# A change to a kernel

A Trainium2 kernel in raw Bass. Each change is traced through the code before it is run; then its result is given, and at the end why.

## The inputs

From the reference program:

~~~python
kernel_name = 'mk_gnn_preln_d2_gnn_r32_42a811'
~~~

The reference program's inputs, by name, type and shape:

~~~text
x: float32 [3125, 256]
src: int32 [50000]
dst: int32 [50000]
edge_attr_64: float32 [50000, 64]
edge_type_64: int32 [50000]
L0_gnn_W1: float32 [320, 256]
L0_gnn_b1: float32 [256]
L0_gnn_W2: float32 [256, 256]
L0_gnn_b2: float32 [256]
L0_gnn_Wg: float32 [320, 256]
L0_gnn_bg: float32 [256]
L0_gnn_gamma: float32 [256]
L0_gnn_beta: float32 [256]
L1_gnn_query_emb: float32 [256]
L1_gnn_Wq: float32 [256, 256]
L1_gnn_bq: float32 [256]
L1_gnn_Wk: float32 [256, 256]
L1_gnn_bk: float32 [256]
L1_gnn_Wv: float32 [256, 256]
L1_gnn_bv: float32 [256]
L1_gnn_rel_w: float32 [64, 64]
L1_gnn_Wo: float32 [256, 256]
L1_gnn_bo: float32 [256]
L1_gnn_gamma: float32 [256]
L1_gnn_beta: float32 [256]
~~~

## The kernel

This version passes the check below. Parts that the changes do not touch are left out, as marked.

~~~python
import concourse.bass as bass
from concourse import mybir
from contextlib import ExitStack
NODES, EDGES, HID, EDGE_DIM, RELS, HEADS = 3125, 50000, 256, 64, 64, 4
P = 128
HEAD = HID // HEADS
CHUNK = 256
CHUNKS = -(-EDGES // CHUNK)
WINDOWS = -(-NODES // P)
WPAD = WINDOWS + WINDOWS % 2
BLOCKS = CHUNKS + WINDOWS - 1
HALF_C = CHUNKS // 2
HALF_B = BLOCKS // 2
NO_NODE = 4096
FAR = 8192.0
BIG = 1e30
EPS = 1e-5
SLOTS = 4
POOL_MEANS = 8
GROUPS = (0, 7, 13, 19, 25)
ON_POOL = GROUPS[-2]
TAIL_SLOTS = 4
MID_LAG = (0, 7)
MID = (0, 1) + tuple(range(4, WINDOWS + 1, 3))
SHARES = 64
HEADW = HEAD + 1
VALW = HEADS * HEADW
KVW = HID + VALW
BATCH = 10
BATCHES = BLOCKS // BATCH
ROWS = BATCH * HEADS
KEEP = 2 * BATCH
BROWS = 4
MSGS = 32
LATE = WINDOWS - 1
FIRST_COL = HEADS * (BATCH - 1)
# ... lines 37 to 43 stand in the diff
    ds = bass.ds
    edge_in_tab = nc.dram_tensor("edge_in_tab", (WPAD * P, 2 * HID), f32, kind="Internal").ap()
    kv_tab = nc.dram_tensor("kv_tab", (WINDOWS * P, KVW), f32, kind="Internal").ap()
    row_tab = nc.dram_tensor("row_tab", (BLOCKS, 2, 2 * CHUNK), bf16, kind="Internal").ap()
    step_tab = nc.dram_tensor("step_tab", (BLOCKS, HEADS, CHUNK + 1), f32, kind="Internal").ap()
    rows_tab = nc.dram_tensor("rows_tab", (2, P, WINDOWS * HID), f32, kind="Internal").ap()
    ctx = ExitStack()
    with ctx:
        def sem(name):
            return ctx.enter_context(nc.semaphore(name))
        def sems(name, n):
            return [sem(f"{name}{i}") for i in range(n)]
        def sb(where, name, shape, dt):
            return where.enter_context(nc.sbuf_tensor(name, shape, dt))
        xs = sb(ctx, "xs", [P, WPAD, HID], f32)
        hs = sb(ctx, "hs", [P, WPAD, HID], f32)
        ident = sb(ctx, "ident", [P, P], f32)
        iota_node = sb(ctx, "iota_node", [P, P], f32)
        iota_part = sb(ctx, "iota_part", [P, 1], f32)
        eps_col = sb(ctx, "eps_col", [P, 1], f32)
        one_col = sb(ctx, "one_col", [P, 1], f32)
        stats = sb(ctx, "stats", [P, WPAD, 6], f32)
        mean_var = sb(ctx, "mean_var", [P, WPAD, 2], f32)
        std = sb(ctx, "std", [P, WPAD], f32)
        rstd = sb(ctx, "rstd", [P, WPAD], f32)
        shift = sb(ctx, "shift", [P, WPAD], f32)
        src_col = sb(ctx, "src_col", [P, BLOCKS, 2], i32)
        rel_col = sb(ctx, "rel_col", [P, BLOCKS, 2], f32)
        slot_i = sb(ctx, "slot_i", [1, BLOCKS], i32)
        win_i = sb(ctx, "win_i", [1, BLOCKS], i32)
        ends_row = sb(ctx, "ends_row", [HEADS, 2, BLOCKS], f32)
        rel0_row = sb(ctx, "rel0_row", [HEADS, BATCHES], f32)
        ht_hi = sb(ctx, "ht_hi", [P, 2, 2, P], f32r)
        ht_lo = sb(ctx, "ht_lo", [P, 2, 2, P], f32r)
        share = sb(ctx, "share", [2 * SHARES, P], f32r)
        ln0_sb = sb(ctx, "ln0_sb", [P, 2, HID], f32)
        query_sb = sb(ctx, "query_sb", [P, 2], f32)
        l0 = ExitStack()
        with l0:
            gath = sb(l0, "gath", [P, SLOTS, 2, 2 * HID], f32)
            w_edge_hi = sb(l0, "w_edge_hi", [P, 2 * HID], f32r)
            w_edge_lo = sb(l0, "w_edge_lo", [P, 2 * HID], f32r)
            w2_hi = sb(l0, "w2_hi", [P, 2, HID], f32r)
            w2_lo = sb(l0, "w2_lo", [P, 2, HID], f32r)
            b2_rows = sb(l0, "b2_rows", [P, 2, HID], f32)
            ea_in = sb(l0, "ea_in", [P, SLOTS, CHUNK], f32)
            ea_parts = sb(l0, "ea_parts", [P, SLOTS, CHUNK], f32r)
# ... lines 91 to 105 left out
            src_chunk = sb(l0, "src_chunk", [P, CHUNKS, 2], i32)
# ... lines 107 to 128 left out
            msg = sb(l0, "msg", [P, MSGS, 2 * HID], f32)
        l1 = ExitStack()
        with l1:
# ... lines 132 to 147 left out
            with qt:
# ... lines 149 to 159 left out
                with a1:
                    kept_more = sb(a1, "kept_more", [P, KEEP - 12, 2 * KVW], f32)
                    hot_more = sb(a1, "hot_more", [P, 2, 2, CHUNK], f32r)
                    idx1 = sb(a1, "idx1", [P, 2, BATCH, 2], i32)
                    block_row = sb(a1, "block_row", [P, BROWS, 2, CHUNK], bf16)
# ... lines 165 to 190 left out
        def kept(slot, first, n):
            if slot < KEEP - 12:
                return kept_more[:, slot, :].rearrange("p (i f) -> p i f", i=2)[:, :, first:first + n]
            at = slot - (KEEP - 12)
            rows = (xs if at < 6 else hs)[:].rearrange("p w f -> p (w f)")
            return rows[:, (at % 6) * 2 * KVW:(at % 6 + 1) * 2 * KVW].rearrange("p (i f) -> p i f", i=2)[:, :, first:first + n]
# ... lines 197 to 200 left out
        m_row, through = ln0_sb, ends_row
        bank = [ctx.enter_context(nc.psum_tensor(f"bank{i}", [P, 512], f32)) for i in range(8)]
# ... lines 203 to 212 left out
        gath_in, ea_arrived = sems("gath_in", SLOTS), sems("ea_arrived", SLOTS)
        ea_hi_done, ea_lo_done, z_ready, relu_hi_done, relu_lo_done, gate_done, core_ready = (
            sem(n) for n in ("ea_hi_done", "ea_lo_done", "z_ready", "relu_hi_done", "relu_lo_done",
                             "gate_done", "core_ready"))
        gate_ready, gate_added, msg_done, msg_hi_done, msg_lo_done, dist_done, hot_done, sum_ready, sum_added = (
            sem(n) for n in ("gate_ready", "gate_added", "msg_done", "msg_hi_done", "msg_lo_done", "dist_done", "hot_done",
# ... lines 219 to 228 left out
        brow_in, kept_in = sems("brow_in", BROWS), sems("kept_in", BATCH)
# ... lines 230 to 250 left out
        def after(engine, signal, n):
            if not isinstance(n, int) or n > 0:
                engine.wait_ge(signal, n)
        def pipeline(engine, stages, count, body, straight=False):
# ... lines 255 to 278 left out
                        stage(u - lag)
        def node_phase_over(engine):
            for q in range(2):
                engine.wait_ge(kv_stored[q], 16 * ((WINDOWS + 1 - q) // 2))
        def mid_group(w):
            return max(n for n in range(len(MID) - 1) if MID[n] <= w)
        def norm_count(layer_norm, w):
            ends = [(end - 1 + lag, lag, which, n) for which, lag in ((1, MID_LAG[0]), (2, MID_LAG[1])) for n, end in enumerate(MID[1:])]
            order = [(which, n) for _, lag, which, n in sorted(ends, key=lambda e: (e[0], -e[1]))]
            return 2 + order.index((layer_norm, mid_group(w)))
        block = ctx.enter_context(nc.Block())
        @block.sync
        def _(sp):
            for kind, array in enumerate((src, dst, etype)):
                sp.dma_start(nat_i[:, kind, :, :], array[0:CHUNKS, :].rearrange("(g p) e -> p g e", g=2)).then_inc(nat_in, 16)
            with nc.allow_non_contiguous_dma(reason="one number a chunk"):
                sp.dma_start(ends_i[:, 2, :], dst[1:CHUNKS + 1, 0:1].rearrange("(g p) o -> p (g o)", g=2)).then_inc(nat_in, 16)
            sp.dma_start(xs[:], x.rearrange("(w p) f -> p w f", p=P)).then_inc(x_in, 16)
            sp.dma_start(w_node[:, :, 0:HID], w1[0:HID, :].rearrange("(c p) n -> p c n", p=P)).then_inc(w_in, 16)
            sp.dma_start(w_node[:, :, HID:], wg[0:HID, :].rearrange("(c p) n -> p c n", p=P)).then_inc(w_in, 16)
            sp.dma_start(b_cat_sb[:], b_cat.to_broadcast([P, 2 * HID])).then_inc(w_in, 16)
            for half in range(2):
                rows = slice(half * EDGE_DIM, (half + 1) * EDGE_DIM)
                sp.dma_start(w_edge[rows, 0:HID], w1[HID:HID + EDGE_DIM, :]).then_inc(w_in, 16)
                sp.dma_start(w_edge[rows, HID:], wg[HID:HID + EDGE_DIM, :]).then_inc(w_in, 16)
            sp.dma_start(w2_sb[:], w2.rearrange("(c p) n -> p c n", p=P)).then_inc(w_in, 16)
            for i in range(2):
                sp.dma_start(b2_rows[:, i, :], b2.to_broadcast([P, HID])).then_inc(w_in, 16)
            for i in range(2):
                sp.dma_start(ln0_sb[:, i, :], ln0[i:i + 1, :].to_broadcast([P, HID])).then_inc(lw_in, 16)
            sp.dma_start(query_sb[:], query_col).then_inc(lw_in, 16)
            sp.wait_ge(meta_ready, 1)
            for r in range(2):
                sp.dma_start(row_tab[r * HALF_B:(r + 1) * HALF_B, :, :].rearrange("b v e -> b (v e)"),
                             row_b[:, r, :, :, :].rearrange("p v k e -> p (v k e)")).then_inc(row_out, 16)
            sp.wait_ge(steps_known, 1)
            for r in range(2):
                for h in range(HEADS):
                    sp.dma_start(step_tab[r * HALF_B:(r + 1) * HALF_B, h, :], step_row[:, r, :]).then_inc(steps_out, 16)
            def store_rows(k, q):
                sp.wait_ge(row_ready, 2 * k + q + 1)
                sp.dma_start(edge_in_tab[ds((2 * k + q) * P, P), :], node_row[:, q, :]).then_inc(row_stored[q], 16)
# ... lines 321 to 327 stand in the diff
            chunks_and_blocks(sp, [(load_edges, 0, CHUNKS)])
            sp.wait_ge(sum_added, BLOCKS)
            sp.dma_start(wqkv_sb, wqkv.rearrange("(c p) n -> p c n", p=P)).then_inc(rel_in, 16)
            sp.dma_start(b_qkv_sb[:], b_qkv.to_broadcast([P, 3 * HID])).then_inc(rel_in, 16)
            for half in range(2):
                sp.dma_start(rel_sb[half * RELS:(half + 1) * RELS, :], rel).then_inc(rel_in, 16)
            sp.dma_start(beta1[:], ln1[1:2, :].to_broadcast([P, HID])).then_inc(beta1_in, 16)
            def store_keys_values(w):
                sp.wait_ge(k_done, w + 1)
                sp.wait_ge(v_done, w + 1)
                sp.dma_start(kv_tab[w * P:(w + 1) * P, :], qkv_row[:, w % 2, :]).then_inc(kv_stored[w % 2], 16)
            def save_rows(w):
                sp.wait_ge(h2_done, w + 1)
                sp.dma_start(rows_tab[1, :, w * HID:(w + 1) * HID], hs[:, w, :]).then_inc(rows_saved[1], 16)
                sp.wait_ge(beta1_added, w + 1)
                sp.dma_start(rows_tab[0, :, w * HID:(w + 1) * HID], xs[:, w, :]).then_inc(rows_saved[0], 16)
            chunks_and_blocks(sp, [(save_rows, 1, WINDOWS), (store_keys_values, 2, WINDOWS)])
            sp.wait_ge(row_out, 32)
            sp.wait_ge(steps_out, 2 * HEADS * 16)
            sp.wait_ge(consts, 2)
            def load_block_row(k, q):
                b = KEEP * k + q
                slot = q % BROWS
                after(sp, hot_t_done, b - BROWS + 1)
                for half in range(2):
                    sp.dma_start(block_row[half * RELS:(half + 1) * RELS, slot, :, :].rearrange("p k e -> p (k e)"),
                                 row_tab[ds(b, 1), half, :].to_broadcast([RELS, 2 * CHUNK])).then_inc(brow_in[slot], 16)
            def load_steps(k, q):
                if q % BATCH == 0:
                    g, half = 2 * k + q // BATCH, q // BATCH
                    after(sp, max_done, g - 1)
                    sp.dma_start(steps_in[0:ROWS, half, :], step_tab[ds(KEEP * k + q, BATCH), :, :].rearrange("b h e -> (b h) e")).then_inc(steps_arrived[half], 16)
            pipeline(sp, [(load_block_row, 0), (load_steps, 4)], BLOCKS, KEEP)
            sp.wait_ge(query_fetched, BLOCKS)
            sp.dma_start(hs_back[:].rearrange("p w f -> p (w f)"), rows_tab[1, :, 0:WINDOWS * HID]).then_inc(rows_back, 16)
            sp.dma_start(xs_back[:].rearrange("p w f -> p (w f)"), rows_tab[0, :, 0:WINDOWS * HID]).then_inc(rows_back, 16)
            sp.wait_ge(weighted_done, BLOCKS - KEEP + TAIL_SLOTS)
            sp.dma_start(b_o_sb[:], b_o.to_broadcast([2 * SHARES, HID])).then_inc(ow_in, 16)
            sp.dma_start(gamma1[:], ln1[0:1, :].to_broadcast([P, HID])).then_inc(ow_in, 16)
            sp.dma_start(wo_sb[:], wo.rearrange("(c p) n -> p c n", p=P)).then_inc(ow_in, 16)
            for w in range(WINDOWS):
                q = w % 4
                after(sp, mix_done, w - 3)
                sp.dma_start(v_in[:, q, :], kv_tab[w * P:(w + 1) * P, HID:]).then_inc(v_arrived[q], 16)
            for w in range(WINDOWS):
                rows = min(P, NODES - w * P)
# ... lines 374 to 377 left out
                sp.dma_start(out[w * P:w * P + rows, :], hs_back[0:rows, w, :]).then_inc(y_stored, 16)
            sp.wait_ge(y_stored, 16 * WINDOWS)
        @block.gpsimd
        def _(pool):
# ... lines 382 to 399 left out
            def gather_node_rows(c):
                after(pool, gate_added, c - SLOTS + 1)
                for i in range(2):
                    g.indirect_dma_start(gath[:, c % SLOTS, i, :], None, edge_in_tab,
                                         bass.IndirectOffsetOnAxis(ap=src_chunk[:, c, i:i + 1], axis=0)).then_inc(gath_in[c % SLOTS], 16)
# ... lines 405 to 410 left out
            def gather_keys_values(first, u, turn=0):
# ... lines 412 to 414 left out
                after(pool, weighted_done, b - KEEP + 1)
# ... lines 416 to 425 left out
            g.tensor_tensor(step_row[:, :, 1:CHUNK], far_row[:, :, 0:CHUNK - 1], far_row[:, :, 1:], ALU.subtract).then_inc(steps_known, 1)
# ... lines 427 to 432 left out
            chunks_and_blocks(pool, [(gather_node_rows, 0, CHUNKS), (odd_one_hot, 4, CHUNKS)])
# ... lines 434 to 444 left out
            step(g.tensor_tensor(follows[:, 1:], ends_row[:, 0, 1:], ends_row[:, 1, 0:BLOCKS - 1], ALU.subtract))
            step(g.tensor_scalar(follows[:, 1:], follows[:, 1:], 0.0, None, ALU.is_equal))
            step(g.tensor_tensor(whole, ends_row[:, 0, :], ends_row[:, 1, :], ALU.subtract))
# ... lines 448 to 456 left out
            step(g.tensor_scalar(into[:], into[:], BIG, BIG, ALU.mult, ALU.subtract))
            g.tensor_scalar(through[:], through[:], BIG, BIG, ALU.mult, ALU.subtract).then_inc(segments_known, 1)
# ... lines 459 to 474 left out
            for u in range(KEEP):
                if u == KEEP - 12:
                    pool.wait_ge(rows_saved[0], 16 * WINDOWS)
                if u == KEEP - 6:
                    pool.wait_ge(rows_saved[1], 16 * WINDOWS)
                gather_keys_values(0, u)
            with pool.Fori(1, BLOCKS // KEEP) as k:
                for u in range(KEEP):
                    gather_keys_values(KEEP * k, u, k)
            pool.wait_ge(inv_done, 1)
            for w in range(POOL_MEANS):
                heads = agg[:, w, :].rearrange("p (h d) -> p h d", h=HEADS)[:, :, 0:HEAD]
                g.tensor_tensor(heads, heads, inv[:, w, :].unsqueeze(2).to_broadcast([P, HEADS, HEAD]), ALU.mult).then_inc(pool_mean_done, 1)
            pool.wait_ge(rows_back, 2 * 16)
            pool.wait_ge(ow_in, 3 * 16)
            for w in range(ON_POOL + 1):
                if w < ON_POOL:
                    pool.wait_ge(x2_normed, w + 1)
                    g.tensor_tensor(hs_back[:, w, :], hs_back[:, w, :], gamma1[:], ALU.mult).then_inc(x2_scaled, 1)
                if w >= 1:
                    pool.wait_ge(x2_scaled, w)
                    g.tensor_tensor(hs_back[:, w - 1, :], hs_back[:, w - 1, :], xs_back[:, w - 1, :], ALU.add).then_inc(y_early_done, 1)
        @block.scalar
        def _(act):
            s = nc.scalar
            act.wait_ge(consts, 1)
            s.mul(share[:], ones_c[0:2 * SHARES, 0:P], 1 / SHARES).then_inc(act_consts, 1)
            act.wait_ge(w_in, 10 * 16)
            s.copy(w_node_hi[:], w_node[:]).then_inc(w_hi_done, 1)
            s.copy(w_edge_hi[:], w_edge[:]).then_inc(w_hi_done, 1)
            s.copy(w2_hi[:], w2_sb[:]).then_inc(w_hi_done, 1)
            def normed(done):
                def stage(k, q):
                    w = 2 * k + q
                    s.activation(hs[:, ds(w, 1), :].rearrange("p o f -> p (o f)"),
                                 xs[:, ds(w, 1), :].rearrange("p o f -> p (o f)"), ACT.Relu,
                                 bias=shift[:, ds(w, 1)], scale=rstd[:, ds(w, 1)]).then_inc(done, 1)
                return stage
            def high_rows(k, q):
                w = 2 * k + q
                act.wait_ge(ht_ready, w + 1)
                after(act, proj_ready, w - 1)
                s.copy(ht_hi[:, q, :, :], bank[q][:, 0:HID].rearrange("p (c n) -> p c n", c=2)).then_inc(ht_hi_done, 1)
            def far_rows(k, q):
                if isinstance(k, int) and k == 0 and q == 0:
                    act.wait_ge(meta_ready, 1)
                    s.mul(far_row[:].rearrange("p r e -> p (r e)"), bank[2][0:HALF_B, :], FAR_APART).then_inc(far_done, 1)
            act.wait_ge(var_done, 1)
            s.activation(std[:], mean_var[:, :, 1], ACT.Sqrt, bias=eps_col[:]).then_inc(std_done, 1)
# ... lines 524 to 533 stand in the diff
                s.activation(relu_hi[:, c % 2, :], bank[c % 2][:], ACT.Relu).then_inc(relu_hi_done, 1)
            def gates(c):
                act.wait_ge(gate_added, c + 1)
                after(act, msg_done, c - 1)
                s.activation(gate[:, c % 2, :], gate_in[:, c % 2, :], ACT.Sigmoid).then_inc(gate_done, 1)
            def high_message(b):
                m = act.value_load(slot_i[0:1, ds(b, 1)], min_val=0, max_val=MSGS - 1)
                act.wait_ge(msg_done, b + 1)
                after(act, sum_ready, b - 1)
                s.copy(msg_hi[:, b % 2, :, :].rearrange("p i f -> p (i f)"), msg[:, ds(m, 1), :].rearrange("p o f -> p (o f)")).then_inc(msg_hi_done, 1)
            def distances(b):
                if b % 2 == 0:
                    after(act, hot_done, b // 2)
                    for i in range(2):
                        last = s.activation(dist[:, i, :], iota_node[:], ACT.Square, bias=rel_col[:, ds(b, 1), i], scale=-1.0)
                    last.then_inc(dist_done, 1)
            def one_hot(b):
                if b % 2 == 0:
                    act.wait_ge(dist_done, b // 2 + 1)
                    after(act, sum_ready, b - 1)
                    s.activation(hot[:, 0, :, :], dist[:], ACT.Relu, bias=one_col[:], scale=-1.0).then_inc(hot_done, 1)
            def seed(n):
                if n < 2:
                    act.wait_ge(row_ready, WPAD)
                after(act, msg_done, n - 1)
                s.copy(bank[4 + n % 2][:], b2_rows[:].rearrange("p i f -> p (i f)")).then_inc(seeded, 1)
            chunks_and_blocks(act, [(split_edges, 0, CHUNKS), (one_hot, 4, CHUNKS), (distances, 3, CHUNKS), (relu_inner, 2, CHUNKS),
                                    (gates, 3, CHUNKS), (high_message, 4, CHUNKS), (seed, 2, CHUNKS)])
            act.wait_ge(lw_in, 3 * 16)
            s.mul(query_sb[:], query_sb[:], 0.1)
            act.wait_ge(rel_in, 4 * 16)
            s.copy(wqkv_hi[:], wqkv_sb).then_inc(wqkv_hi_done, 1)
            for part in range(2):
                for h in range(HEADS):
                    last = s.mul(rel_parts[:, part * P + h * PART:part * P + (h + 1) * PART], rel_sb[:, part * PART:(part + 1) * PART], 0.2)
            last.then_inc(rel_done, 1)
            def deviation1(w):
                if w + 1 in MID:
                    some = slice(MID[mid_group(w)], w + 1)
                    act.wait_ge(var_done, norm_count(1, w))
                    s.activation(std[:, some], mean_var[:, some, 1], ACT.Sqrt, bias=eps_col[:]).then_inc(std_done, 1)
            def norm_messages(w):
                act.wait_ge(norm_done, norm_count(1, w))
                s.activation(hs[:, w, :], hs[:, w, :], ACT.Identity, bias=shift[:, w:w + 1], scale=rstd[:, w:w + 1]).then_inc(n1_done, 1)
            def deviation2(w):
                if w + 1 in MID:
                    some = slice(MID[mid_group(w)], w + 1)
# ... lines 581 to 585 left out
            def bias_high(w):
                if w == 0:
                    act.wait_ge(bias_done, 1)
                    s.copy(b_kq_parts[:], b_all[:].rearrange("p (i f) -> p i f", f=HID)[:, ::2, :]).then_inc(w_hi_done, 1)
            def high_rows2(w):
# ... lines 591 to 593 left out
                s.copy(ht_hi[:, q, :, :], bank[q][:, 0:HID].rearrange("p (c n) -> p c n", c=2)).then_inc(ht2_hi_done, 1)
            def copy_k(w):
# ... lines 596 to 598 left out
                s.copy(qkv_row[:, w % 2, 0:HID], bank[2 + w % 2][:, 0:HID]).then_inc(k_done, 1)
# ... lines 600 to 604 left out
            def fetch_query(k, q):
                b = KEEP * k + q
                w = act.value_load(win_i[0:1, ds(b, 1)], min_val=0, max_val=WINDOWS - 1)
                after(act, query_ready, b - 1)
                s.copy(q_now[:, q % 2, :, :].rearrange("p t f -> p (t f)"),
                       q_tab[:, ds(w, 1), :, :].rearrange("p o t f -> p (o t f)")).then_inc(query_fetched, 1)
            def copy_keys(k, q):
                b = KEEP * k + q
                act.wait_ge(key_ready, b + 1)
                s.copy(kept(q, 0, CHUNK), bank[q % 2][:].rearrange("p (c e) -> p c e", c=2)).then_inc(key_copied, 1)
            def node_distances(k, q):
                b = KEEP * k + q
# ... lines 617 to 620 left out
            def one_hot1(k, q):
                b = KEEP * k + q
# ... lines 623 to 625 left out
            def copy_scores(k, q):
                if q % BATCH == BATCH - 1:
# ... lines 628 to 630 left out
                    s.copy(s_row[:], bank[4][:, 0:CHUNK]).then_inc(scores_copied, 1)
# ... lines 632 to 639 left out
            def copy_weights(k, q):
                if q % BATCH == BATCH - 1:
# ... lines 642 to 644 left out
                    s.copy(weight_col[:, half, :, :], bank[5][:, P:3 * P].rearrange("p (i r) -> p i r", i=2)[:, :, 0:ROWS]).then_inc(weights_done, 1)
            act.wait_ge(q_lo_done, WINDOWS)
            pipeline(act, [(fetch_query, 0), (copy_keys, 1), (copy_weights, 6), (exponents, 5), (one_hot1, 17), (node_distances, 16), (copy_scores, 2)],
                     BLOCKS, KEEP, straight=True)
            act.wait_ge(ow_in, 3 * 16)
            s.copy(b_o_parts[:], b_o_sb[:]).then_inc(bo_hi_done, 1)
# ... lines 651 to 655 left out
            def copy_mixed(w):
                act.wait_ge(mt_ready, w + 1)
                after(act, o_ready, w - 1)
                s.copy(mixed_t[:, w % 2, :, :], bank[w % 2][:, 0:HID].rearrange("p (c n) -> p c n", c=2)).then_inc(mt_copied, 1)
            def deviation(n):
                some = slice(GROUPS[n], GROUPS[n + 1])
# ... lines 662 to 679 left out
        def _(dve):
# ... lines 681 to 693 left out
            v.scalar_tensor_tensor(count[:], in0=ends_w[:, 1, :], scalar=1.0, in1=ends_w[:, 0, :], op0=ALU.add, op1=ALU.subtract).then_inc(lists_made, 1)
            v.scalar_tensor_tensor(jump[:], in0=ends_w[:, 2, :], scalar=-1.0, in1=ends_w[:, 1, :], op0=ALU.add, op1=ALU.subtract).then_inc(lists_made, 1)
            dve.wait_ge(tallies_made, 1)
            step(v.tensor_copy(last_b[:], bank[0][0:HALF_C, 0:2]))
            step(v.tensor_tensor(first_b[:], last_b[:], count[:], ALU.subtract))
# ... lines 699 to 701 left out
            v.tensor_tensor(chosen[:], chosen[:], passed[:], ALU.subtract).then_inc(lists_made, 1)
            dve.wait_ge(tallies_made, 2)
            step(v.tensor_scalar(slot_i[:], bank[0][0:1, 0:BLOCKS], float(CHUNKS - 1), None, ALU.min))
            v.tensor_scalar(slot_i[:], slot_i[:], MSGS - 1, None, ALU.bitwise_and)
# ... lines 706 to 712 left out
            v.tensor_tensor(w_node_lo[:], w_node[:], w_node_hi[:], ALU.subtract).then_inc(w_lo_done, 1)
            v.tensor_tensor(w_edge_lo[:], w_edge[:], w_edge_hi[:], ALU.subtract)
            v.tensor_tensor(w2_lo[:], w2_sb[:], w2_hi[:], ALU.subtract).then_inc(w_lo_done, 1)
            def row_statistics(rows, w):
                return v.bn_stats(stats[:, ds(w, 1), :].rearrange("p o s -> p (o s)"), rows[:, ds(w, 1), :].rearrange("p o f -> p (o f)"))
            def aggregate_statistics(first, end):
                step(v.engine_nop())
                for w in range(first, end):
                    last = v.bn_aggr(mean_var[:, w, :], stats[:, w, :])
                last.then_inc(var_done, 1)
            def statistics(rows):
                for w in range(WPAD):
                    row_statistics(rows, w)
                aggregate_statistics(0, WPAD)
            def scale_and_shift(n, some=slice(0, WPAD)):
                dve.wait_ge(std_done, n)
                step(v.reciprocal(rstd[:, some], std[:, some]))
                v.scalar_tensor_tensor(shift[:, some], in0=mean_var[:, some, 0], scalar=-1.0, in1=rstd[:, some], op0=ALU.mult, op1=ALU.mult).then_inc(norm_done, 1)
            dve.wait_ge(x_in, 16)
            statistics(xs)
            scale_and_shift(1)
            dve.wait_ge(tallies_made, 3)
            v.tensor_copy(src_col[:].rearrange("p b i -> p i b"), bank[0][:, 0:2 * BLOCKS].rearrange("p (i b) -> p i b", i=2))
            v.tensor_copy(src_chunk[:].rearrange("p c i -> p i c"), bank[6][:, 0:2 * CHUNKS].rearrange("p (i c) -> p i c", i=2))
            v.tensor_copy(rel_col[:].rearrange("p b i -> p i b"), bank[1][:, 0:2 * BLOCKS].rearrange("p (i b) -> p i b", i=2))
            v.tensor_copy(ends_row[:], bank[4][0:HEADS, 0:2 * BLOCKS].rearrange("p (i b) -> p i b", i=2))
            step(v.tensor_scalar(dst_row[:], bank[2][0:HALF_B, :].rearrange("p (r e) -> p r e", r=2), 255.0, -1.0, ALU.min, ALU.max))
            v.tensor_copy(rel0_row[:], bank[5][0:HEADS, 0:BATCHES])
            types = bank[3][0:HALF_B, :].rearrange("p (r e) -> p r e", r=2)
            v.tensor_copy(row_b[:, :, 0, 1, :], types)
            v.tensor_scalar(row_b[:, :, 1, 1, :], types, float(RELS), None, ALU.add)
            v.tensor_copy(row_b[:, :, 0, 0, :], dst_row[:])
            v.tensor_copy(row_b[:, :, 1, 0, :], dst_row[:]).then_inc(meta_ready, 1)
            def low_rows(k, q):
                w = 2 * k + q
                dve.wait_ge(ht_hi_done, w + 1)
                v.tensor_tensor(ht_lo[:, q, :, :], bank[q][:, 0:HID].rearrange("p (c n) -> p c n", c=2), ht_hi[:, q, :, :],
                                ALU.subtract).then_inc(ht_lo_done, 1)
            def add_bias(k, q):
                w = 2 * k + q
                dve.wait_ge(proj_ready, w + 1)
                if not isinstance(w, int) or w >= 2:
                    dve.wait_ge(row_stored[q], 16 * k)
# ... lines 756 to 765 stand in the diff
                                       op0=ALU.max, op1=ALU.subtract).then_inc(relu_lo_done, 1)
            def add_gate(c):
                dve.wait_ge(gate_ready, c + 1)
                v.tensor_tensor(gate_in[:, c % 2, :].rearrange("p (i f) -> p i f", i=2),
                                bank[2 + c % 2][:].rearrange("p (i f) -> p i f", i=2), gath[:, c % SLOTS, :, HID:],
                                ALU.add).then_inc(gate_added, 1)
            def message(c):
                dve.wait_ge(core_ready, c + 1)
                dve.wait_ge(gate_done, c + 1)
                after(dve, msg_lo_done, c - MSGS + LATE + 1)
                v.tensor_tensor(msg[:, c % MSGS, :], bank[4 + c % 2][:], gate[:, c % 2, :], ALU.mult).then_inc(msg_done, 1)
            def low_message(b):
                if b >= CHUNKS:
                    for i in range(2):
                        last = v.tensor_scalar(hot_late[:, b % 2, i, :], iota_node[:], rel_col[:, b, i:i + 1], None, ALU.is_equal)
                    last.then_inc(hot_late_done, 1)
                    return
                m = dve.value_load(slot_i[0:1, ds(b, 1)], min_val=0, max_val=MSGS - 1)
                dve.wait_ge(msg_hi_done, b + 1)
                v.tensor_tensor(msg_lo[:, b % 2, :, :].rearrange("p i f -> p (i f)"), msg[:, ds(m, 1), :].rearrange("p o f -> p (o f)"),
                                msg_hi[:, b % 2, :, :].rearrange("p i f -> p (i f)"), ALU.subtract).then_inc(msg_lo_done, 1)
            def add_sums(b):
                w = dve.value_load(win_i[0:1, ds(b, 1)], min_val=0, max_val=WINDOWS - 1)
                dve.wait_ge(sum_ready, b + 1)
                after(dve, sum_added, b)
                rows = hs[:, ds(w, 1), :].rearrange("p o f -> p (o f)")
                v.tensor_tensor(rows, rows, bank[6 + b % 2][:, 0:HID], ALU.add).then_inc(sum_added, 1)
            dve.wait_ge(steps_out, 2 * HEADS * 16)
            dve.wait_ge(row_out, 32)
            chunks_and_blocks(dve, [(low_relu, 2, CHUNKS), (add_gate, 2, CHUNKS), (message, 3, CHUNKS), (low_edges, 0, CHUNKS),
                                    (low_message, 4, BLOCKS), (add_sums, 5, BLOCKS)])
            dve.wait_ge(sum_added, BLOCKS)
            def message_stats(w):
                row_statistics(hs, w)
                if w + 1 in MID:
                    step(v.engine_nop())
                    for r in range(MID[mid_group(w)], w + 1):
                        last = v.bn_aggr(mean_var[:, r, :], stats[:, r, :])
                    last.then_inc(var_done, 1)
            def message_shift(w):
                if w + 1 in MID:
                    some = slice(MID[mid_group(w)], w + 1)
# ... lines 808 to 819 left out
            def x1_shift(w):
                if w + 1 in MID:
                    some = slice(MID[mid_group(w)], w + 1)
# ... lines 823 to 826 left out
            def low_weights(w):
                if w == 0:
                    dve.wait_ge(wqkv_hi_done, 1)
                    v.tensor_tensor(wqkv_lo[:], wqkv_sb, wqkv_hi[:], ALU.subtract).then_inc(wqkv_lo_done, 1)
# ... lines 831 to 835 left out
            def bias_low(w):
                if w == 0:
                    dve.wait_ge(w_hi_done, 4)
                    v.tensor_tensor(b_kq_parts[SHARES:, :, :], b_all[SHARES:, :].rearrange("p (i f) -> p i f", f=HID)[:, ::2, :],
                                    b_kq_parts[SHARES:, :, :], ALU.subtract).then_inc(w_lo_done, 1)
            def low_rows2(w):
                q = w % 2
                dve.wait_ge(ht2_hi_done, w + 1)
                v.tensor_tensor(ht_lo[:, q, :, :], bank[q][:, 0:HID].rearrange("p (c n) -> p c n", c=2), ht_hi[:, q, :, :],
                                ALU.subtract).then_inc(ht2_lo_done, 1)
# ... lines 846 to 852 left out
            def low_q(w):
                dve.wait_ge(q_hi_done, w + 1)
                v.scalar_tensor_tensor(q_tab[:, w, 1, :], in0=bank[6 + w % 2][:, 0:HID], scalar=1 / HEAD ** 0.5, in1=q_tab[:, w, 0, :],
                                       op0=ALU.mult, op1=ALU.subtract).then_inc(q_lo_done, 1)
# ... lines 857 to 862 left out
            for part in range(2):
                for h in range(HEADS):
                    cols = slice(part * P + h * PART, part * P + (h + 1) * PART)
                    last = v.scalar_tensor_tensor(rel_parts[RELS:, cols], in0=rel_sb[RELS:, part * PART:(part + 1) * PART], scalar=0.2,
                                                  in1=rel_parts[RELS:, cols], op0=ALU.mult, op1=ALU.subtract)
            last.then_inc(rel_done, 1)
            def one_hot_t(k, q):
                b = KEEP * k + q
                slot = q % BROWS
                dve.wait_ge(brow_in[slot], 32 * ((KEEP // BROWS) * k + q // BROWS + 1))
                after(dve, query_ready, b - 3)
                v.tensor_scalar(hot_t(q).rearrange("p k e -> p (k e)"), block_row[:, slot, :, :].rearrange("p k e -> p (k e)"),
                                iota_part[:], None, ALU.is_equal).then_inc(hot_t_done, 1)
            def products(k, q):
                b = KEEP * k + q
# ... lines 878 to 880 left out
            def pair_parts(k, q):
                b = KEEP * k + q
# ... lines 883 to 899 left out
            def running_maxima(k, q):
# ... lines 901 to 903 left out
                first = KEEP * k + half * BATCH
# ... lines 905 to 922 left out
                v.tensor_scalar(top[:, 1:2], run_max[:, half, 0, 0:1], top[:, 0:1], follows[:, ds(first, 1)], ALU.subtract, ALU.mult).then_inc(shrunk, 1)
                dve.wait_ge(shrunk, g + 1)
                v.tensor_scalar(shrink[0:HEADS, :], ident[0:HEADS, 0:HEADS], top[:, 1:2], None, ALU.mult).then_inc(carry_done, 1)
            def segment_maxima(k, q):
# ... lines 927 to 936 left out
                v.tensor_tensor(m_row[0:ROWS, 0, :], s_row[0:ROWS, :], m_row[0:ROWS, 1, :], ALU.subtract).then_inc(max_done, 1)
            def weight_values(k, q):
                b = KEEP * k + q
# ... lines 940 to 946 left out
            def rescale(k, q):
                if q % BATCH:
                    return
                g, first = 2 * k + q // BATCH, KEEP * k + q
# ... lines 951 to 953 left out
                rows = agg[:, ds(w, 1), :].rearrange("p o (h d) -> p (o h) d", h=HEADS)
                v.tensor_tensor(rows, rows, factor[:].unsqueeze(2).to_broadcast([P, HEADS, HEADW]), ALU.mult).then_inc(rescaled, 1)
            def add_agg(k, q):
                b = KEEP * k + q
# ... lines 958 to 963 left out
                rows = agg[:, ds(w, 1), :].rearrange("p o f -> p (o f)")
                v.tensor_tensor(rows, rows, bank[6 + q % 2][:, 0:VALW], ALU.add).then_inc(agg_added, 1)
# ... lines 966 to 972 left out
            pipeline(dve, [(one_hot_t, 0), (products, 2), (rescale, 19), (add_agg, 19), (pair_parts, 2), (weight_values, 17), (local_maxima, 3),
                           (running_maxima, 4), (segment_maxima, 5)], BLOCKS, KEEP, straight=True)
# ... lines 975 to 980 left out
            v.tensor_tensor(b_o_parts[SHARES:, :], b_o_sb[SHARES:, :], b_o_parts[SHARES:, :], ALU.subtract).then_inc(bo_lo_done, 1)
# ... lines 982 to 999 left out
            for w in range(WINDOWS + 4):
# ... lines 1001 to 1003 left out
                for n in range(len(GROUPS) - 2):
                    if w == GROUPS[n + 1] + 3:
                        aggregate_statistics(GROUPS[n], GROUPS[n + 1])
                    if w == GROUPS[n + 1] + 4:
                        scale_and_shift(2 * (len(MID) - 1) + 2 + n, slice(GROUPS[n], GROUPS[n + 1]))
            aggregate_statistics(ON_POOL, WINDOWS)
            dve.wait_ge(var_done, 2 * (len(MID) - 1) + len(GROUPS))
            for w in range(ON_POOL, WINDOWS):
                v.scalar_tensor_tensor(hs_back[:, w, :], in0=hs_back[:, w, :], scalar=mean_var[:, w, 0:1], in1=gamma1[:],
                                       op0=ALU.subtract, op1=ALU.mult).then_inc(x2_centred, 1)
# ... lines 1014 to 1020 left out
        def _(pe):
# ... lines 1022 to 1038 left out
            for i in range(2):
                cols = slice(i * BLOCKS, (i + 1) * BLOCKS)
# ... lines 1041 to 1048 left out
            for i in range(2):
                for c in range(2):
                    at = i * CHUNKS + c * HALF_C
                    mm(bank[6][:, at:at + HALF_C], nat_f[:, 0, c, i * P:(i + 1) * P], ident[0:HALF_C, 0:HALF_C], True, True)
            for c in range(2):
                mm(bank[5][0:HEADS, 0:BATCHES], nat_f[:, 1, c, 0:1].to_broadcast([HALF_C, HEADS]), chosen[:, c, ::BATCH], c == 0, False)
            mm(bank[5][0:HEADS, 0:BATCHES], ones_c[0:1, 0:HEADS], neg_off[0:1, ::BATCH], False, True)
            for r in range(2):
                some = slice(r * HALF_B, (r + 1) * HALF_B)
                cols = slice(r * CHUNK, (r + 1) * CHUNK)
                for c in range(2):
                    mm(bank[2][0:HALF_B, cols], chosen[:, c, some], nat_f[:, 1, c, :], c == 0, False)
                mm(bank[2][0:HALF_B, cols], neg_off[0:1, some], ones_c[0:1, :], False, True)
                for c in range(2):
                    last = mm(bank[3][0:HALF_B, cols], chosen[:, c, some], nat_f[:, 2, c, :], c == 0, c == 1)
            last.then_inc(tallies_made, 1)
            pe.wait_ge(meta_ready, 1)
            pe.wait_ge(w_in, 10 * 16)
            def transpose_rows(rows, source_done, freed, ready):
                def stage(k, q):
                    w = 2 * k + q
                    pe.wait_ge(source_done, w + 1)
                    after(pe, freed, w - 1)
                    for c in range(2):
                        last = tr(bank[q][:, c * P:(c + 1) * P], rows[:, w, c * P:(c + 1) * P], c == 0, c == 1)
                    last.then_inc(ready, 1)
                return stage
            def three_products(to, q, hi, lo, cols, start=True, stop=True):
                for c in range(2):
                    mm(to, ht_hi[:, q, c, :], hi[:, c, cols], start and c == 0, False)
                    mm(to, ht_hi[:, q, c, :], lo[:, c, cols], False, False)
                    last = mm(to, ht_lo[:, q, c, :], hi[:, c, cols], False, stop and c == 1)
                return last
            def project_nodes(k, q):
                w = 2 * k + q
                pe.wait_ge(ht_lo_done, w + 1)
                after(pe, row_ready, w - 1)
                three_products(bank[4 + q][:], q, w_node_hi, w_node_lo, slice(0, 2 * HID)).then_inc(proj_ready, 1)
            pe.wait_ge(w_lo_done, 2)
            pipeline(pe, [(transpose_rows(hs, h_done, ht_lo_done, ht_ready), 0), (project_nodes, 1)], WPAD, 2, straight=True)
            pe.wait_ge(row_ready, WPAD)
            pe.wait_ge(act_consts, 1)
            pe.wait_ge(far_done, 1)
# ... lines 1092 to 1098 stand in the diff
                        tr(to[:, i * P:(i + 1) * P], gath[:, slot, i, m * P:(m + 1) * P], i == 0, False)
                    mm(to, w_edge_hi[:, m * P:(m + 1) * P], ea_parts[:, slot, :], False, False)
                    last = mm(to, w_edge_lo[:, m * P:(m + 1) * P], ea_parts[:, slot, :], False, True)
                last.then_inc(z_ready, 1)
                for i in range(2):
                    to = bank[2 + c % 2][:, i * HID:(i + 1) * HID]
                    mm(to, ea_parts[:, slot, i * P:(i + 1) * P], w_edge_hi[:, HID:], True, False)
                    last = mm(to, ea_parts[:, slot, i * P:(i + 1) * P], w_edge_lo[:, HID:], False, True)
                last.then_inc(gate_ready, 1)
            def onto(out_, lhs, rhs):
                return nc.tensor.matmul(out_, lhsT=lhs, rhs=rhs, start=False, stop=False, skip_group_check=True)
            def core(n):
                pe.wait_ge(seeded, n + 1)
                pe.wait_ge(relu_lo_done, n + 1)
                for i in range(2):
                    to = bank[4 + n % 2][:, i * HID:(i + 1) * HID]
                    for c in range(2):
                        tile = slice(c * CHUNK + i * P, c * CHUNK + (i + 1) * P)
                        onto(to, relu_hi[:, n % 2, tile], w2_hi[:, c, :])
                        onto(to, relu_hi[:, n % 2, tile], w2_lo[:, c, :])
                        last = onto(to, relu_lo[:, n % 2, tile], w2_hi[:, c, :])
                last.then_inc(core_ready, 1)
            def sum_messages(b):
                if b >= CHUNKS:
                    m = pe.value_load(slot_i[0:1, b:b + 1], min_val=0, max_val=MSGS - 1)
                    pe.wait_ge(msg_done, CHUNKS)
                    pe.wait_ge(hot_late_done, b - CHUNKS + 1)
                    for i in range(2):
                        last = mm(bank[6 + b % 2][:, 0:HID], hot_late[:, b % 2, i, :],
                                  msg[:, ds(m, 1), i * HID:(i + 1) * HID].rearrange("p o f -> p (o f)"), i == 0, i == 1)
                    last.then_inc(sum_ready, 1)
                    return
                pe.wait_ge(msg_lo_done, b + 1)
                if b % 2 == 0:
                    pe.wait_ge(hot_done, b // 2 + 1)
                else:
                    pe.wait_ge(pool_hot_done, b // 2 + 1)
                to = bank[6 + b % 2][:, 0:HID]
                for i in range(2):
                    mm(to, hot[:, b % 2, i, :], msg_hi[:, b % 2, i, :], i == 0, False)
                    last = mm(to, hot[:, b % 2, i, :], msg_lo[:, b % 2, i, :], False, i == 1)
                last.then_inc(sum_ready, 1)
            chunks_and_blocks(pe, [(edge_inputs, 0, CHUNKS), (sum_messages, 4, BLOCKS), (core, 1, CHUNKS)])
            pe.wait_ge(sum_added, BLOCKS)
            pe.wait_ge(rel_in, 4 * 16)
            pe.wait_ge(wqkv_hi_done, 1)
            for c in range(2):
                query = query_sb[:, c:c + 1].to_broadcast([P, P])
                mm(bank[0][:], query, wqkv_sb[:, c, 0:2 * HID], c == 0, c == 1)
# ... lines 1148 to 1156 left out
            def project_qkv(w):
# ... lines 1158 to 1164 left out
                three_products(bank[6 + q][:, 0:HID], q, wqkv_hi, wqkv_lo, slice(2 * HID, 3 * HID), start=False)
                three_products(bank[2 + q][:, 0:HID], q, wqkv_hi, wqkv_lo, slice(0, HID), start=False)
                three_products(bank[4 + q][:, 0:HID], q, wqkv_hi, wqkv_lo, slice(HID, 2 * HID)).then_inc(qkv_ready, 1)
# ... lines 1168 to 1174 left out
            def keys_and_queries(k, q):
                b = KEEP * k + q
# ... lines 1177 to 1192 left out
            def add_heads(k, q):
                b = KEEP * k + q
# ... lines 1195 to 1222 left out
            def aggregate(k, q):
                b = KEEP * k + q
# ... lines 1225 to 1231 left out
            pipeline(pe, [(keys_and_queries, 0), (ends_of_rows, 3), (carry_to_rows, 4), (aggregate, 17), (add_heads, 1), (weights_to_columns, 5)],
                     BLOCKS, KEEP, straight=True)
# ... lines 1234 to 1252 left out
def kernel(x, src, dst, edge_attr_64, edge_type_64, L0_gnn_W1, L0_gnn_b1, L0_gnn_W2, L0_gnn_b2, L0_gnn_Wg, L0_gnn_bg,
# ... lines 1254 to 1259 left out
    def rows(a, n, fill):
# ... lines 1261 to 1272 left out
    arrays = {
        "x": x_pad,
        "src": rows(src, CHUNKS + 1, 0),
        "dst": rows(dst, CHUNKS + 1, NO_NODE),
        "etype": rows(edge_type_64, CHUNKS + 1, 0),
        "ea": np.ascontiguousarray(rows(edge_attr_64, CHUNKS, 0).transpose(0, 2, 1)),
# ... lines 1279 to 1298 left out
~~~

## The check

Each version is built for the chip and then run in the instruction-level simulator with its race detector on. The run must end, and the outputs must be finite and agree with the reference within bounds. A version can fail by a data race, a semaphore race, a deadlock, NaN or inf, wrong values, a read of memory that it has not written, or a refusal by the build. The simulator fills memory that was never written with NaN and refuses most reads of bytes that still belong to an earlier tile. The race detector takes semaphore waits and drains, with what follows from them, as order. Queue order serves between TensorE's matmuls and transposes, except in the row-tile case below; on another engine it does not order a compute instruction's write after an earlier compute instruction's read, whatever the distance. It also counts as data races, when nothing orders them, two engines on one PSUM bank and 32-partition quadrant, reads included; two matmuls from different row tiles of one tiling mode into one bank and quadrant; and two Pool instructions in which different Q7 cores both read or both write the same 16 partitions, the cores being counted from each operand's start partition. A wait on an engine's compute instruction covers its earlier compute instructions. Most reads of SBUF or PSUM bytes last written under another tensor's name are refused, padding included.

## Change 1, to the kernel above

~~~diff
--- before.py
+++ after.py
@@ -37,7 +37,7 @@
 PART = HEAD // 2
 FAR_APART = 2.0 ** 100
 assert MID[-1] == WINDOWS
-assert CHUNKS % (2 * SLOTS) == SLOTS and MSGS % SLOTS == 0 and MSGS > LATE + 4 and BLOCKS % KEEP == 0 and KEEP % BROWS == 0
+assert CHUNKS % 2 == 0 and CHUNKS % (2 * SLOTS) == SLOTS and MSGS % SLOTS == 0 and MSGS > LATE + 4 and BLOCKS % KEEP == 0 and KEEP % BROWS == 0
 def build(nc, x, src, dst, etype, ea, w1, wg, b_cat, w2, b2, ln0, query_col, wqkv, b_qkv, rel, wo, b_o, ln1, out):
     f32, i32, f32r, bf16 = mybir.dt.float32, mybir.dt.int32, mybir.dt.float32r, mybir.dt.bfloat16
     ALU, ACT, AX = mybir.AluOpType, mybir.ActivationFunctionType, mybir.AxisListType
@@ -321,7 +321,7 @@
             pipeline(sp, [(store_rows, 0)], WPAD, 2)
             def load_edges(c):
                 slot = c % SLOTS
-                after(sp, ea_lo_done, c - SLOTS + 1)
+                after(sp, ea_lo_done, (c - SLOTS) // 2 + 1)
                 chunk = ea[ds(c, 1), :, :].rearrange("o d e -> (o d) e")
                 for half in range(2):
                     sp.dma_start(ea_in[half * EDGE_DIM:(half + 1) * EDGE_DIM, slot, :], chunk).then_inc(ea_arrived[slot], 16)
@@ -524,10 +524,14 @@
             act.wait_ge(norm_done, 1)
             pipeline(act, [(normed(h_done), 0), (far_rows, 2), (high_rows, 1)], WPAD, 2)
             def split_edges(c):
+                if c % 2:
+                    return
                 slot = c % SLOTS
                 act.wait_ge(ea_arrived[slot], 32 * (c // SLOTS + 1))
-                after(act, z_ready, c - SLOTS + 1)
-                s.copy(ea_parts[:, slot, :], ea_in[:, slot, :]).then_inc(ea_hi_done, 1)
+                act.wait_ge(ea_arrived[slot + 1], 32 * (c // SLOTS + 1))
+                after(act, z_ready, c + 1 - SLOTS + 1)
+                after(act, gate_ready, c + 1 - SLOTS + 1)
+                s.copy(ea_parts[:, slot:slot + 2, :], ea_in[:, slot:slot + 2, :]).then_inc(ea_hi_done, 1)
             def relu_inner(c):
                 act.wait_ge(z_ready, c + 1)
                 after(act, core_ready, c - 1)
@@ -756,10 +760,13 @@
                 v.tensor_tensor(node_row[:, q, :], bank[4 + q][:], b_cat_sb[:], ALU.add).then_inc(row_ready, 1)
             pipeline(dve, [(low_rows, 0), (add_bias, 1)], WPAD, 2)
             def low_edges(c):
+                if c % 2:
+                    return
                 slot = c % SLOTS
-                dve.wait_ge(ea_hi_done, c + 1)
+                dve.wait_ge(ea_hi_done, c // 2 + 1)
                 rows = slice(EDGE_DIM, 2 * EDGE_DIM)
-                v.tensor_tensor(ea_parts[rows, slot, :], ea_in[rows, slot, :], ea_parts[rows, slot, :], ALU.subtract).then_inc(ea_lo_done, 1)
+                both = slice(slot, slot + 2)
+                v.tensor_tensor(ea_parts[rows, both, :], ea_in[rows, both, :], ea_parts[rows, both, :], ALU.subtract).then_inc(ea_lo_done, 1)
             def low_relu(c):
                 dve.wait_ge(relu_hi_done, c + 1)
                 v.scalar_tensor_tensor(relu_lo[:, c % 2, :], in0=bank[c % 2][:], scalar=0.0, in1=relu_hi[:, c % 2, :],
@@ -1092,7 +1099,7 @@
             def edge_inputs(c):
                 slot = c % SLOTS
                 pe.wait_ge(gath_in[slot], 32 * (c // SLOTS + 1))
-                pe.wait_ge(ea_lo_done, c + 1)
+                pe.wait_ge(ea_lo_done, c // 2 + 1)
                 for m in range(2):
                     to = bank[c % 2][:, m * CHUNK:(m + 1) * CHUNK]
                     for i in range(2):
~~~

### Trace

1. The hunks in order.
- Assert: adds `CHUNKS % 2 == 0`.
- SP `load_edges`: the wait on `ea_lo_done` goes from `c - SLOTS + 1` to `(c - SLOTS) // 2 + 1`. It touches `ea_in`.
- Activation `split_edges`: returns on odd c. On even c it waits on two `ea_arrived` slots, `z_ready` and `gate_ready`, and copies two slots of `ea_in` to `ea_parts`. `ea_hi_done` rises once per pair.
- Vector `low_edges`: returns on odd c, subtracts two slots on partitions 64-127, and raises `ea_lo_done` once per pair.
- TensorE `edge_inputs`: the wait on `ea_lo_done` goes from `c + 1` to `c // 2 + 1`. It guards what follows on banks 0-3.

2. Assert. CHUNKS = ceil(50000/256) = 196, which is even; 196 % 8 = 4 = SLOTS. It holds. WINDOWS is 25 and BLOCKS is 220.

3. Does `load_edges` reuse a slot too early? For c = 0..3 the count is -1, -1, 0, 0, so there is no wait. For c = 4 and 5 it is 1, which is pair (0,1). For c = 6 and 7 it is 2, pair (2,3). For c = 100 it is 49, pair (96,97); for c = 195 it is 96, pair (190,191). Each is the pair holding chunk c-4. The subtract reads only the upper half of `ea_in`, but it waits on `ea_hi_done`, which follows the copy's read of all partitions. The count is exact.

4. Does `split_edges` wait for both inputs? At c = 2, slot = 2, and `ea_arrived[2]` and `[3]` are each waited on for 32. At c = 4 the slots are 0 and 1 at 64. At c = 194, slot 2 and 194 // 4 = 48 give 1568 on both. Slots stay within 0..3, because an even c gives slot 0 or 2. Each slot semaphore has its own two DMAs of 16 per trip. The next trip's loads wait for `ea_lo_done`, which follows the copy, so increments of two trips cannot mix. This closes.

5. Does the copy overwrite `ea_parts` while TensorE reads it? At c = 4 it overwrites chunks 0 and 1. `z_ready` and `gate_ready` are waited on for 4+1-4+1 = 2, so both chunks' inner and gate products are over. At c = 194 the waits are for 192, chunk 191. The added `gate_ready` wait closes the later chunk of the pair, whose gate products come after `z_ready`.

6. Could that wait deadlock? At Activation trip c, `relu_inner(c-3)` of trip c-1 has already waited for `z_ready` c-2. The gate products of chunk c-3 follow in the same `edge_inputs` with no wait between. SP's load of chunk c+1 needs only the previous pair's `ea_lo_done`. No cycle is found.

7. Is the subtract legal? Partitions 64-127 are the start for all three operands, so both SBUF inputs share a quadrant. Shapes are [64, 2, 256] each. The output coincides exactly with one input, as an elementwise form. `ea_hi_done` for c = 0, 2, 194 is waited on for 1, 2, 98; the copies number 98. This is sound.

8. Data arrival for TensorE. c = 0 and 1 wait for 1; c = 2 and 3 for 2; c = 195 for 98. Each covers the pair, so the stationary and moving data are ready.

9. The old wait also carried an order to earlier Vector instructions; what did it protect? `edge_inputs(c)` writes `bank[c % 2]` and `bank[2 + c % 2]`, and shows no wait other than `gath_in` and `ea_lo_done`. The readers of chunk c-2 are `relu_inner`, `low_relu` and, on the gate bank, `add_gate(c-2)`. The Vector list begins `(low_relu, 2), (add_gate, 2), (message, 3), (low_edges, 0)`. The body of `chunks_and_blocks` is left out; with stages in list order, as the visible `stage(u - lag)` suggests, trip c runs `low_relu(c-2)`, `add_gate(c-2)`, `message(c-3)`, `low_edges(c)`. The old wait for `c + 1` therefore covered `add_gate(c-2)`.

10. Even c now. c = 4 waits for 3, raised by `low_edges(4)` in trip 4, after `add_gate(2)`. Bank 2 is free. The inner bank is covered too.

11. Odd c now. c = 3 waits for `3 // 2 + 1` = 2, raised by `low_edges(2)` in Vector trip 2. What precedes it is `low_relu(0)` and `add_gate(0)`. `edge_inputs(3)` writes `bank[3]` with start=True, and `add_gate(1)`, in Vector trip 3, reads `bank[3]`. Is another path present?
- `core(1)` in TensorE trip 2 waits for `relu_lo_done` 2, raised by `low_relu(1)`. That instruction stands just before `add_gate(1)`, not after it. It does free `bank[1]`.
- `core(1)` also waits for `seeded` 2. `seed(1)` follows `gates(0)` in Activation trip 3, which waited for `gate_added` 1, chunk 0 only.
- `gath_in[3]`: `gather_node_rows(3)` waits for `gate_added` 0, so for nothing.

No path reaches `add_gate(1)`.

12. A middle trip, c = 101, bank 3, reader `add_gate(99)`, needing `gate_added` 100. `ea_lo_done` 51 comes from `low_edges(100)`, after `add_gate(98)`. `relu_lo_done` 100 comes from `low_relu(99)`. The seed of chunk 99 waits for `msg_done` 98, and Activation's `gates(98)` gives `gate_added` 99. The gather of 101 gives `gate_added` 98. `sum_messages(96)` waits for `msg_lo_done` 97 and `hot_done` 49, both older. The order is one short again. The last odd trip, 195 against `add_gate(193)`, is the same.

13. What does that mean in the memory? TensorE writes and Vector reads one PSUM bank on all quadrants. The Trainium skill's PSUM page says the hardware does not arbitrate such an overlap and a semaphore must guard it by bank and quadrant. The core and inner matmuls may delay the write in time, but a delay is no semaphore order, and the race detector takes only waits.

14. Other Vector-order uses of `ea_lo_done`: SP uses it for `ea_in` only, closed in step 3. The inner bank at odd c is closed by `core(c-2)`. `gath` slots are guarded by `gate_added` separately.

15. Weighing. Counts, slots and shapes of the pairing are right, and no deadlock shows. The loss is the order from `add_gate(c-2)` to the gate products of odd c, first at chunk 3 on bank 3. It does not depend on data. The remaining doubt is the hidden body of `chunks_and_blocks`. The forecast is a data race on a PSUM gate bank.

Verdict before the run: it fails with a data race (chance of passing: 10 in 100).

### Result

The version failed with a data race.

~~~text
PsumBankConflict: PSUM bank conflict (core 0): PE WRITE(bank3) and the earlier DVE READ(bank3) both use PSUM bank 3, partitions 0-31, and nothing orders them: the earlier instruction is DVE instruction #148 and engine PE is only synchronized with DVE instructions through #147.
Prior Instruction I-16526 : DVE TensorTensor wait:S[gate_ready]>=2 out=[dt.float32@gate_in_set+512:[[1024, 128], [1, 512]]] in=[dt.float32@bank3_set:[[512, 128], [1, 512]], dt.float32@gath_set+1280:[[4096, 128], [512, 2], [1, 256]]] op=AluOpType.add  update:S[gate_added]++1
Current Instruction I-34248 :  PE Matmult out=[dt.float32@bank3_set:[[512, 128], [1, 256]]] in=[dt.float32r@w_edge_hi_set+256:[[512, 128], [1, 256]], dt.float32r@ea_parts_set+768:[[1024, 128], [1, 128]]] start_tensor_calc=True stop_tensor_calc=False tile_size=(128, 128) tile_position=(0, 0) 
~~~

## Trying a fix

Step 11 found this fault: DVE #148 is `add_gate(1)`, waiting for `gate_ready` 2 and reading bank3; the PE write is `edge_inputs(3)`, whose pair wait reaches only #147. The gate products need `gate_added` c - 1.

~~~diff
--- before.py
+++ after.py
@@ -1108,4 +1108,5 @@
                     last = mm(to, w_edge_lo[:, m * P:(m + 1) * P], ea_parts[:, slot, :], False, True)
                 last.then_inc(z_ready, 1)
+                after(pe, gate_added, c - 1)
                 for i in range(2):
                     to = bank[2 + c % 2][:, i * HID:(i + 1) * HID]
~~~

At chunk 3 the new wait asks for 2, which `add_gate(1)` raises; at 101 it asks for 100 and at 195 for 194, so every odd bank is free before start=True. The old wait for `low_edges(c)` implied the same count, and `add_gate(c - 2)` needs only products of chunk c - 2, so no cycle should arise. The inner banks stay covered by `core(c - 2)`. What remains is an order lost in left-out lines, such as the odd one-hot on Pool. Chance of passing: 88 in 100.

The patched version passed the check.

The simulator run confirms the cure; nothing was run on a chip. The new wait restores the order from `add_gate(c-2)` to the gate products that the old wait gave. For even c it is redundant. The top of `edge_inputs` would also serve. How far each wait reaches across trips, and so the try's claims about the old wait and about `core(c - 2)`, rests on the body of `chunks_and_blocks`, which is left out. "whose pair wait reaches only #147": it ends at `low_edges(2)`; `core(1)` likely reaches #147. "needs only products of chunk c - 2": `low_relu(c-2)` also precedes it.

## Why change 1 failed

The deciding rule is in the check's text: two engines on one PSUM bank and quadrant need an order, and a wait on an engine's compute instruction covers its earlier compute instructions. Before the change `pe.wait_ge(ea_lo_done, c + 1)` supplied that order by way of the Vector queue; `edge_inputs` never had a wait of its own for the gate bank.

A chip is exposed too: the Trainium skill's PSUM page says such an overlap raises an error and corrupts reads.

The trace in hindsight. Step 11 decided it, and step 12's numbers hold on recount.

Two side remarks are false. Step 6: "needs only the previous pair's `ea_lo_done`"; at c = 4 the load of chunk 5 waits for 1, pair (0,1), while the previous pair is (2,3). The absence of a deadlock there still stands. Step 13: "the race detector takes only waits"; it takes drains as well.

Step 6 and steps 9 to 12 rested on a guess at the left-out body of `chunks_and_blocks`. The message fits that order, and the patched version's pass shows no fault in what steps 3 to 7 accept.

To carry over. When a per-chunk semaphore is made per-pair, list every buffer and PSUM bank its waits protected through the queue order of the incrementing engine, and recheck odd chunks, whose wait now ends at an instruction one trip earlier.
